# A change to a kernel

A Trainium2 kernel in raw Bass for eight cores. Each change is traced through the code before it is run; then its result is given, and at the end why.

## The kernel

This version passes the check below. Parts that the changes do not touch are left out, as marked.

~~~python
from contextlib import ExitStack
import numpy as np
import concourse.bass as bass
from concourse import mybir
F32 = mybir.dt.float32
F32R = mybir.dt.float32r
BF16 = mybir.dt.bfloat16
U8 = mybir.dt.uint8
I32 = mybir.dt.int32
ACT = mybir.ActivationFunctionType
ALU = mybir.AluOpType
AX = mybir.AxisListType
CORES = 8
P = 128
SQ, SK, D = 256, 512, 128
QT, KT = SQ // P, SK // P
H0, DK = 16, 8
SIDE = 4
# ... lines 19 to 23 left out
GH = H0 // GROUPS
# ... lines 25 to 35 left out
E0, F0 = 8, 512
FC = F0 // P
# ... lines 38 to 40 left out
JOINED = {
    "first": (("X", QT * D), ("ident", P)),
    "keys": (("ctxT", SK), ("wkT", QUADS * P), ("bk", QUADS), ("bklow", QUADS), ("klow", 1)),
    "queries": (("wqT", QUADS * P), ("bq", QUADS), ("bqlow", QUADS), ("qlow", 1)),
    "values": (("CN", KT * D), ("wvT", D), ("bv", 1), ("gx", 1), ("bx", 1)),
    "consts": (("boB", D), ("woT", D), ("sel", SIDE), ("w1c", 3 * TH), ("w2T", TH), ("w3c", P), ("b1c", 1), ("b2c", 1), ("b3c", 1)),
    "late": (("rmsw", 1), ("gwT", E0), ("rank", E0), ("b1t", E0 * FC), ("b2t", D), ("gl", D), ("bl", D), ("gout", D), ("bout", D), ("rw", E1), ("biasB", E1)),
}
LN_EPS, RMS_EPS = 1e-5, 1e-6
# ... lines 50 to 64 left out
    def wait(self, later=0):
        self.eng.wait_ge(self.sem, self.n - later)
    def done(self, ins):
        self.mark(ins)
        self.wait()
# ... lines 70 to 84 left out
def build(nc, dram, out):
    es = ExitStack()
    with es:
# ... lines 88 to 90 left out
        with nc.Block() as block:
# ... lines 92 to 113 left out
            def _(dve):
                st = Steps(dve, s["dve_steps"])
# ... lines 116 to 119 left out
def tensors(nc, es):
    t = {}
    def sb(name, shape, dt=F32):
        a = es.enter_context(nc.sbuf_tensor(name, shape, dt))
        t[name] = a
# ... lines 125 to 127 left out
        sb(name, [P, sum(n for _, n in parts)])
# ... lines 129 to 132 left out
    t["X"] = t["X"].rearrange("p (t d) -> p t d", t=QT)
    t["CN"] = t["CN"].rearrange("p (t d) -> p t d", t=KT)
# ... lines 135 to 137 left out
    t["b2t"] = t["b2t"][0:E0, :]
    t["bqs"] = t["queries"][:, QUADS * P:QUADS * P + 2 * QUADS]
    sb("Xn", [P, QT, D])
    sb("XnT", [P, SQ])
    two("XnTp", [P, SQ], F32R)
    sb("stats", [P, QT, 6])
    sb("mv", [P, QT, 2])
    sb("ystats", [P, QT, 6])
    sb("ymv", [P, QT, 2])
# ... lines 147 to 153 stand in the diff
    t["OT0"] = t["front"][:, 0:QUADS * SQ].rearrange("p (k q) -> p k q", k=QUADS)
    t["masked"] = t["front"][:, 0:NK1].rearrange("p (a k) -> p a k", a=2)
    t["OT"] = [t["front"][:, NK1 + i * SQ:NK1 + (i + 1) * SQ] for i in range(2)]
    for n in ("ksum", "qsum"):
        sb(n, [P, QUADS])
    sb("Q1", [P, QUADS, SQ], F32R)
    sb("K1", [P, QUADS, SK], F32R)
    sb("V0", [P, KT, H0, WIDE])
    sb("prodsel", [P, H0])
    sb("e1all", [P, 4 * QT * SK])
    t["e1"] = [t["e1all"][:, i * QT * SK:(i + 1) * QT * SK].rearrange("p (q k) -> p q k", q=QT) for i in range(NE1ST)]
    t["hT"] = [t["e1all"][:, i * SQ:(i + 1) * SQ] for i in range(2 * FC)]
    t["eA"] = [t["e1all"][:, i * NK1:(i + 1) * NK1].rearrange("p (a k) -> p a k", a=2) for i in range(2)]
    after = 2 * FC * SQ
# ... lines 168 to 170 left out
    sb("e2all", [P, 3 * KT * SQ])
# ... lines 172 to 186 left out
    sb("W1p0", [P, E0, F0], F32R)
    sb("W1p1", [P, E0, F0], F32R)
    t["W1p"] = [t["W1p0"], t["W1p1"]]
    sb("W2", [P, E0, FC, D])
    sb("W1raw", [P, E0, F0])
    n = KT * SQ
    room = [t["e2all"][:, i * n:(i + 1) * n] for i in range(3)]
    room += [t["W2"][:, e:e + 2, :, :].rearrange("p e c d -> p (e c d)") for e in (E0 // 2, E0 // 2 + 2)]
# ... lines 195 to 198 left out
    t["e2"] = [a.rearrange("p (j q) -> p j q", j=KT) for a in room]
    w2flat = t["W2"][:, :, :, :].rearrange("p e c d -> p (e c d)")
    t["eT"] = [a[:, 0:KJ * 2 * SQ].rearrange("p (j h q) -> p j h q", j=KJ, h=2) for a in (t["e2all"], w2flat)]
    two("gwp", [P, E0], F32R)
    for n in ("L", "ex", "base", "key", "k1", "k2", "G"):
        sb(n, [P, QT, E0])
    for n in ("mx", "den", "kmx"):
        sb(n, [P, QT])
    sb("cstats", [P, KT, 6])
    sb("cmv", [P, KT, 2])
    sb("cr1", [P, KT])
    sb("crstd", [P, KT])
# ... lines 211 to 230 left out
    t["QB"], t["Klow"] = (t["W1p"][0][:, :, :].rearrange("p e f -> p (e f)")[:, behind + i * (IC - 1) * SQ:behind + (i + 1) * (IC - 1) * SQ]
                          .rearrange("p (c q) -> p c q", c=IC - 1) for i in range(2))
    low = t["W1p"][1][:, :, :].rearrange("p e f -> p (e f)")
    t["Qlow"] = [low[:, behind + i * (IC - 1) * SQ:behind + (i + 1) * (IC - 1) * SQ].rearrange("p (c q) -> p c q", c=IC - 1) for i in range(2)]
    t["Klowc"] = t["e2all"][:, 0:(IC - 1) * SK].bitcast(F32R).rearrange("p (c k) -> p c k", c=IC - 1)
    up = [w[:, :, :].rearrange("p e f -> p (e f)") for w in t["W1p"]]
    t["upp"] = [[w[:, i * NE1 * D:(i + 1) * NE1 * D] for w in up] for i in range(2)]
    return t
def semaphores(nc, es):
# ... lines 240 to 257 stand in the diff
def load_first(sp, nc, t, s, dram):
    sp.dma_start(t["first"][:, :], dram["first"]).then_inc(s["first_loaded"], 16)
    sp.dma_start(t["values"][:, :], dram["values"]).then_inc(s["values_loaded"], 16)
    sp.dma_start(t["consts"][:, :], dram["consts"]).then_inc(s["consts_loaded"], 16)
    sp.dma_start(t["wqkvraw"], dram["wqkv"]).then_inc(s["wqkv_loaded"], 16)
def load_weights(sp, nc, t, s, dram):
    sp.dma_start(t["maskB"][:, :], dram["mask"].to_broadcast([P, SK // 4])).then_inc(s["mask_loaded"], 16)
    for h in range(2):
        e = slice(h * E0 // 2, (h + 1) * E0 // 2)
        sp.dma_start(t["W1raw"][:, e, :], dram["eW1"][:, e, :]).then_inc((s["up0a_loaded"], s["up0b_loaded"])[h], 16)
    sp.dma_start(t["late"][:, :], dram["late"]).then_inc(s["late_loaded"], 16)
    sp.dma_start(t["W2"][:, 0:E0 // 2, :, :], dram["eW2"][:, 0:E0 // 2, :, :]).then_inc(s["down0a_loaded"], 16)
# ... lines 270 to 274 left out
    sp.wait_ge(s["w1_split"], E0)
# ... lines 276 to 278 left out
    sp.dma_start(t["W2"][:, E0 // 2:E0, :, :], dram["eW2"][:, E0 // 2:E0, :, :]).then_inc(s["down0b_loaded"], 16)
# ... lines 280 to 288 left out
def move_pairs(sp, t, s):
# ... lines 290 to 295 left out
    for pairs, jobs, done in ((slice(1, 2), 2, s["pair1_moved"]), (slice(2, IC), 4, s["pairs_moved"])):
        sp.wait_ge(s["job_dve"], jobs)
# ... lines 298 to 305 left out
def store(sp, nc, t, s, out):
    sp.wait_ge(s["z_added"], NE1)
    sp.dma_start(out.rearrange("(t p) d -> p t d", p=P), t["X"][:, :, :]).then_inc(s["stored"], 16)
    sp.wait_ge(s["stored"], 16)
def root_scale(pool, st, nc, t, var, r1, out, eps, done):
    st.done(nc.gpsimd.tensor_scalar(r1, var, eps, None, ALU.add))
    nc.gpsimd.tensor_tensor(out, r1, t["mhalf"][:, 0:r1.shape[1]], ALU.pow).then_inc(done, 1)
    pool.wait_ge(done, 1)
def router_exps(pool, nc, t, shifted, done):
    pool.wait_ge(shifted, 1)
    nc.gpsimd.tensor_tensor(t["ex"][:, :, :], t["base"][:, :, :], t["ex"][:, :, :], ALU.pow).then_inc(done, 1)
    pool.wait_ge(done, 1)
def split_weights(pool, st, nc, raw, high, low):
    st.done(nc.gpsimd.tensor_copy(high, raw))
    return nc.gpsimd.tensor_tensor(low, raw, high.bitcast(F32), ALU.subtract)
# ... lines 321 to 332 stand in the diff
        pool.wait_ge(s["k_whole"], k)
        nc.gpsimd.tensor_tensor(t["K1"][:, k, :], t["Kf"], t["Kh"][:, k, :].bitcast(F32), ALU.subtract).then_inc(s["k_ready"], 1)
        pool.wait_ge(s["k_ready"], k + 1)
        pool.wait_ge(s["q_whole"], k)
        nc.gpsimd.tensor_tensor(t["Q1"][:, k, :], t["Qf"], t["Qh"][:, k, :].bitcast(F32), ALU.subtract).then_inc(s["q_ready"], 1)
        pool.wait_ge(s["q_ready"], k + 1)
    low_parts(1)
    pool.wait_ge(s["ct_out"], 1)
    split_weights(pool, st, nc, t["LT"][:, 0:SK], t["LTp"][0][:, 0:SK], t["LTp"][1][:, 0:SK]).then_inc(s["lv_ready"], 1)
# ... lines 342 to 349 left out
    pool.wait_ge(s["wqkv_split"], 2)
    low_parts(3)
    pool.wait_ge(s["features"], 1)
    split_weights(pool, st, nc, t["wkvraw"][:, k], t["wkvp"][0][:, k], t["wkvp"][1][:, k]).then_inc(s["wqkv_split"], 1)
    pool.wait_ge(s["wqkv_split"], 3)
    for e in range(E0):
        pool.wait_ge(s["up0a_loaded"] if e < E0 // 2 else s["up0b_loaded"], 16)
        if e == E0 - 1:
# ... lines 358 to 367 stand in the diff
    for i in range(2):
        last = ((i + 1) * NE1 * D - 1) // F0
# ... lines 370 to 384 stand in the diff
            dve.wait_ge(*last_ready)
        st.mark(nc.vector.bn_stats(stats[:, i, :], src[:, i, :]))
    for i in range(tiles):
        st.wait(later=tiles - 1 - i)
        ins = nc.vector.bn_aggr(mv[:, i, :], stats[:, i, :])
    ins.then_inc(done, 1)
def normed(dve, nc, t, out, src, mv, rstd, tiles, scales, done):
    dve.wait_ge(scales, 1)
    for i in range(tiles):
        ins = nc.vector.tensor_scalar(out[:, i, :], src[:, i, :], mv[:, i, 0:1], rstd[:, i:i + 1], ALU.subtract, ALU.mult)
    ins.then_inc(done, 1)
def attention0_tensor(pe, nc, t, s):
    ps = t["ps"]
    def keys(k):
# ... lines 399 to 402 left out
        nc.tensor.matmul(ps[:, K_BANK[k], :], t["wkT"][:, k * P:(k + 1) * P], t["ctxT"], start=True, stop=True).then_inc(s["k_mm"], 1)
    def queries(k):
        if k == 0:
            pe.wait_ge(s["queries_loaded"], 16)
            pe.wait_ge(s["xt_ready"], 1)
        if k >= 2:
            pe.wait_ge(s["k_whole"], k - 1)
        nc.tensor.matmul(ps[:, Q_BANK[k], 0:SQ], t["wqT"][:, k * P:(k + 1) * P], t["XnT"][:, :], start=True, stop=True).then_inc(s["q_mm"], 1)
    def values0():
        pe.wait_ge(s["values_loaded"], 16)
        pe.wait_ge(s["q_whole"], 1)
        for j in range(KT):
            mm = nc.tensor.matmul(ps[:, 5, j * P:(j + 1) * P], t["ctxT"][:, j * P:(j + 1) * P], t["wvT"], start=True, stop=True)
        mm.then_inc(s["v_mm"], 1)
    def context_transpose():
        pe.wait_ge(s["cn_ready"], 1)
        for j in range(KT):
            mm = nc.tensor.transpose(ps[:, 6, j * P:(j + 1) * P], t["CN"][:, j, :], t["ident"])
        mm.then_inc(s["ct_mm"], 1)
    def score1(h):
        base, quad = WIDE * (h % SIDE), h // SIDE
        if h % SIDE == 0:
            pe.wait_ge(s["k_ready"], quad + 1)
            pe.wait_ge(s["q_ready"], quad + 1)
# ... lines 427 to 432 left out
    def maxima_transpose(i):
        pe.wait_ge(s["s1_min"], (i + 1) * GH)
        pe.wait_ge(s["q_whole"], QUADS - 1)
# ... lines 436 to 456 left out
    def score2_free(g):
# ... lines 458 to 460 left out
        before = [x for x in range(g) if s2_banks(x)[0] == b]
        if before:
            pe.wait_ge(s["e2_ready"], before[-1] + 1)
        else:
            pe.wait_ge(s["e1_ready"], H0 if b < 4 else 1)
            pe.wait_ge(s["v_out"], 1)
# ... lines 467 to 471 left out
    def score2(g):
        score2_free(g)
        for j in range(KT):
            mm = score2_tile(g, j)
        mm.then_inc(s["s2_mm"], 1)
    def score2_pair(g):
        score2_free(g)
        score2_free(g + 1)
        for j in range(KT):
            for x in (g, g + 1):
                mm = score2_tile(x, j)
                if j == KT - 1:
                    mm.then_inc(s["s2_mm"], 1)
    def values(k, tiles=range(KT)):
        if tiles[0] == 0:
            pe.wait_ge(s["e2_ready"], SIDE * (k + 1))
            if k == 0:
                pe.wait_ge(s["v_out"], 1)
                pe.wait_ge(s["k_whole"], QUADS - 1)
# ... lines 491 to 494 left out
        for j in tiles:
            for g in range(SIDE):
                h = SIDE * k + g
                mm = nc.tensor.matmul(ps[g * WIDE:(g + 1) * WIDE, values0_bank(k), 0:SQ], t["V0"][:, j, h, :], t["e2"][h % NE2][:, j, :],
                                      start=(j == 0), stop=(j == KT - 1))
        if tiles[-1] == KT - 1:
# ... lines 501 to 519 left out
    pe.wait_ge(s["zeros_set"], 1)
# ... lines 521 to 523 left out
    pe.wait_ge(s["xn_ready"], 1)
    for i in range(QT):
        mm = nc.tensor.transpose(ps[:, 2, i * P:(i + 1) * P], t["Xn"][:, i, :], t["ident"])
    mm.then_inc(s["xt_mm"], 1)
# ... lines 528 to 562 left out
    values(0, range(1, KT))
    score2(g + 3)
    for k in range(1, QUADS - 1):
# ... lines 566 to 573 left out
        values(k, range(1, KT))
# ... lines 575 to 589 left out
    mm.then_inc(s["wo0_mm"], 1)
    keys1(2)
    keys1(3)
NV1 = 2
def context_values1(pe, nc, t, s, j):
    if j == 0:
        pe.wait_ge(s["lv_ready"], 1)
        pe.wait_ge(s["wqkv_split"], 1)
    product(nc, t["ps"][:, v1_bank(j), :], lambda p: t["LTp"][p][:, j * P:(j + 1) * P],
# ... lines 599 to 606 stand in the diff
    act.dma_start(t["queries"][:, :], dram["queries"]).then_inc(s["queries_loaded"], 16)
    def high_keys(k):
        act.wait_ge(s["k_mm"], k + 1)
        nc.scalar.activation(t["Kh"][:, k, :], ps[:, K_BANK[k], :], ACT.Identity, scale=t["klow"],
                             bias=t["bklow"][:, k:k + 1]).then_inc(s["k_high"], 1)
        if k:
            if k > 1:
                act.wait_ge(s["k_ready"], k)
            nc.scalar.activation(t["Kf"], ps[:, K_BANK[k], :], ACT.Identity, bias=t["bk"][:, k:k + 1],
                                 accum_out=t["ksum"][:, k:k + 1]).then_inc(s["k_whole"], 1)
    def high_queries(k):
        act.wait_ge(s["q_mm"], k + 1)
        nc.scalar.activation(t["Qh"][:, k, :], ps[:, Q_BANK[k], 0:SQ], ACT.Identity, scale=t["qlow"],
                             bias=t["bqlow"][:, k:k + 1]).then_inc(s["q_high"], 1)
        if k:
            if k > 1:
# ... lines 623 to 630 stand in the diff
    high_keys(0)
    act.wait_ge(s["bq_ready"], 1)
    high_queries(0)
    def exps1(h):
        act.wait_ge(s["s1_min"], h + 1)
        if h >= NE1ST:
            act.wait_ge(s["e1_used"], h - NE1ST + 1)
        for q in range(QT):
            a = nc.scalar.activation(t["e1"][h % NE1ST][:, q, :], ps[:, 2 * (h % 2) + q, :], ACT.Exp, scale=-1.0,
                                     bias=t["minv"][h // GH][:, h % SIDE, h % GH // SIDE, q:q + 1])
        a.then_inc(s["e1_ready"], 1)
    def exps2(g):
# ... lines 643 to 649 left out
        if g == NE2 - 1:
            act.wait_ge(s["w1_split"], E0)
# ... lines 652 to 654 left out
        nc.scalar.activation(t["e2"][g % NE2][:, :, :].rearrange("p j q -> p (j q)"),
                             ps[:, b:b + 2, :].rearrange("p a b -> p (a b)"), ACT.Exp,
                             scale=t["tscale"][:, c:c + 1]).then_inc(s["e2_ready"], 1)
# ... lines 658 to 660 left out
    def temperature(i):
        act.wait_ge(s["m1_mm"], i + 1)
        nc.scalar.activation(t["h1"][:, :], ps[0:TH, 7, P:P + GH], ACT.Gelu, bias=t["b1c"][:, :]).then_inc(s["g1"], 1)
        act.wait_ge(s["m2_mm"], i + 1)
        nc.scalar.activation(t["h2"][:, :], ps[0:TH, 7, P + 32:P + 32 + GH], ACT.Gelu, bias=t["b2c"][:, :]).then_inc(s["g2"], 1)
    def inverse(i):
        act.wait_ge(s["logt_ready"], i + 1)
        nc.scalar.activation(t["invt"][:, :], t["logt"][:, :], ACT.Exp, scale=-1.0).then_inc(s["invt_ready"], 1)
# ... lines 669 to 671 left out
    for h in range(H0):
        exps1(h)
# ... lines 674 to 678 left out
        if h == V_STEP:
            act.wait_ge(s["v0_set"], 1)
            act.wait_ge(s["v_mm"], 1)
            nc.scalar.copy(t["V0"][:, :, :, 0:DK], ps[:, 5, :].rearrange("p (j h d) -> p j h d", j=KT, h=H0)).then_inc(s["v_out"], 1)
        if h == CT_STEP:
            act.wait_ge(s["values_loaded"], 16)
            act.wait_ge(s["ct_mm"], 1)
            nc.scalar.activation(t["LT"][:, 0:SK], ps[:, 6, :], ACT.Identity, scale=t["gx"], bias=t["bx"]).then_inc(s["ct_out"], 1)
        if h == GH + 1:
            maxima_rows(0)
        if h == GH + 2:
            temperature(0)
        if h == LAG + 1:
            inverse(0)
        if h > LAG:
# ... lines 694 to 711 stand in the diff
    def keys0():
        dve.wait_ge(s["k_high"], 1)
        nc.vector.scalar_tensor_tensor(t["K1"][:, 0, :], ps[:, K_BANK[0], :], t["bk"][:, 0:1], t["Kh"][:, 0, :].bitcast(F32),
                                       ALU.add, ALU.subtract, t["ksum"][:, 0:1]).then_inc(s["k_ready"], 1)
    def queries0():
        dve.wait_ge(s["q_high"], 1)
        nc.vector.scalar_tensor_tensor(t["Q1"][:, 0, :], ps[:, Q_BANK[0], 0:SQ], t["bq"][:, 0:1], t["Qh"][:, 0, :].bitcast(F32),
                                       ALU.add, ALU.subtract, t["qsum"][:, 0:1]).then_inc(s["q_ready"], 1)
    nc.vector.memset(t["zeros"][:, :], 0.0).then_inc(s["zeros_set"], 1)
# ... lines 721 to 727 stand in the diff
    token_stats(dve, st, nc, t["CN"], t["cstats"], t["cmv"], KT, s["c_stats"])
    keys0()
    dve.wait_ge(s["bq_ready"], 1)
    queries0()
    dve.wait_ge(s["c_stats"], 1)
    normed(dve, nc, t, t["CN"], t["CN"], t["cmv"], t["crstd"], KT, s["c_scales"], s["cn_ready"])
    def constants():
        dve.wait_ge(s["consts_loaded"], 16)
        dve.wait_ge(s["xn_ready"], 1)
        st.mark(nc.vector.tensor_tensor(t["X"][:, :, :], t["X"][:, :, :],
                                        t["boB"].rearrange("p (a d) -> p a d", a=1).to_broadcast([P, QT, D]), ALU.add))
        for f, c in enumerate((-1.0 / (SQ * SK), -1.0 / SQ, 1.0 / (SQ * (SK - 1.0) * (SK / 2) ** 2))):
            st.mark(nc.vector.tensor_scalar(t["w1c"][:, f, :], t["w1c"][:, f, :], c, None, ALU.mult))
    def features():
        dve.wait_ge(s["k_ready"], QUADS)
        dve.wait_ge(s["q_ready"], QUADS)
        st.done(nc.vector.tensor_tensor(t["ksum"][:, :], t["ksum"][:, :], t["qsum"][:, :], ALU.mult))
        for i in range(GROUPS):
            ins = nc.vector.tensor_tensor(
                t["prodsel"][:, i * GH:(i + 1) * GH].rearrange("p (g k) -> p g k", g=SIDE),
                t["sel"].rearrange("p (g a) -> p g a", a=1).to_broadcast([P, SIDE, GQ]),
                t["ksum"][:, i * GQ:(i + 1) * GQ].rearrange("p (a k) -> p a k", a=1).to_broadcast([P, SIDE, GQ]), ALU.mult)
        ins.then_inc(s["features"], 1)
    def row_min(h):
        dve.wait_ge(s["s1_mm"], h + 1)
        nc.vector.tensor_reduce(t["minv"][h // GH][:, h % SIDE, h % GH // SIDE, :], ps[:, 2 * (h % 2):2 * (h % 2) + QT, :], AX.X,
                                ALU.min).then_inc(s["s1_min"], 1)
    def variances(i):
# ... lines 756 to 758 left out
        st.mark(nc.vector.tensor_tensor(m, b[:, :, 1], b[:, :, 4], ALU.add))
        st.mark(nc.vector.tensor_tensor(d, b[:, :, 1], b[:, :, 4], ALU.subtract))
        st.mark(nc.vector.tensor_tensor(m2, b[:, :, 2], b[:, :, 5], ALU.add))
        st.wait()
        st.mark(nc.vector.tensor_tensor(dd, d, d, ALU.mult))
        st.mark(nc.vector.reciprocal(r, m))
        st.wait()
        st.mark(nc.vector.scalar_tensor_tensor(v, dd, SK / 4.0, m2, ALU.mult, ALU.add))
        st.mark(nc.vector.tensor_tensor(r2, r, r, ALU.mult))
        st.wait()
        nc.vector.tensor_tensor(t["fvar"][i][:, :], v, r2, ALU.mult).then_inc(s["f_ready"], 1)
    def temperature_log(i):
        dve.wait_ge(s["m3_mm"], i + 1)
        st.done(nc.vector.tensor_scalar(t["logt"][:, :], ps[:, 7, P + 64:P + 64 + GH], t["b3c"][:, :], LOG_T_MIN, ALU.add, ALU.max))
        nc.vector.tensor_scalar(t["logt"][:, :], t["logt"][:, :], LOG_T_MAX, None, ALU.min).then_inc(s["logt_ready"], 1)
    def temperature_scale(i):
        dve.wait_ge(s["invt_ready"], i + 1)
        nc.vector.tensor_scalar(t["tscale"][:, i * GH:(i + 1) * GH], t["invt"][:, :], -0.5 / C0, None,
                                ALU.mult).then_inc(s["t_ready"], 1)
# ... lines 778 to 811 left out
    st.done(nc.vector.reciprocal(t["rz"][:, :, :], o[:, :, :, DK]))
    for q in range(QT):
        ins = nc.vector.tensor_tensor(t["On"][:, q, :].rearrange("p (h d) -> p h d", h=H0), o[:, q, :, 0:DK],
                                      t["rz"][:, q, :].rearrange("p (h a) -> p h a", a=1).to_broadcast([P, H0, DK]), ALU.mult)
    ins.then_inc(s["on_ready"], 1)
    dve.wait_ge(s["wo0_mm"], 1)
    nc.vector.tensor_tensor(t["X"][:, :, :], t["X"][:, :, :], ps[:, 2:2 + QT, 0:P],
                            ALU.add).then_inc(s["x1_ready"], 1)
def experts0_tensor(pe, nc, t, s):
    ps = t["ps"]
    keep_busy(nc, t, 5, 6)
    pe.wait_ge(s["xn1_ready"], 1)
    for i in range(QT):
        mm = nc.tensor.transpose(ps[:, 7, i * P:(i + 1) * P], t["Xn"][:, i, :], t["ident"][:, :])
    mm.then_inc(s["xt1_mm"], 1)
    keep_busy(nc, t, 2, 6)
    pe.wait_ge(s["xt1_high"], 1)
    pe.wait_ge(s["k1_low"], 2)
    def low():
        pe.wait_ge(s["xt1_low"], 1)
    def up(e):
        pe.wait_ge(s["w1_split"], e + 1)
        if e >= 2:
            pe.wait_ge(s["h_out"], (e - 1) * FC)
        for f in range(FC):
            mm = product(nc, ps[:, 2 * (e % 2) + f // 2, (f % 2) * SQ:(f % 2 + 1) * SQ], lambda p: t["W1p"][p][:, e, f * P:(f + 1) * P],
                         lambda p: t["XnTp"][p][:, :], low if e == 0 and f == 0 else None)
            if f % 2:
                mm.then_inc(s["h_mm"], 1)
    def down(e):
        pe.wait_ge(s["down0a_loaded"] if e < E0 // 2 else s["down0b_loaded"], 16)
        pe.wait_ge(s["h_out"], (e + 1) * FC)
# ... lines 844 to 847 left out
        for i in range(QT):
            for f in range(FC):
                mm = nc.tensor.matmul(ps[:, 4 + e % 2, i * P:(i + 1) * P], t["hT"][(e % 2) * FC + f][:, i * P:(i + 1) * P],
                                      t["W2"][:, e, f, :], start=(f == 0), stop=(f == FC - 1))
        mm.then_inc(s["y_mm"], 1)
    up(0)
    pe.wait_ge(s["gw_split"], 1)
    for i in range(QT):
        mm = product(nc, ps[:, 6, i * E0:(i + 1) * E0], lambda p: t["XnTp"][p][:, i * P:(i + 1) * P], lambda p: t["gwp"][p][:, :])
    mm.then_inc(s["l0_mm"], 1)
    for e in range(E0):
        if e + 1 < E0:
            up(e + 1)
        if e == 2:
            pe.wait_ge(s["gates0"], 1)
            for i in range(QT):
                mm = nc.tensor.transpose(ps[0:E0, 7, i * P:(i + 1) * P], t["G"][:, i, :], t["ident"][:, :])
            mm.then_inc(s["gt_mm"], 1)
        if e == 3:
            pe.wait_ge(s["gt_out"], 1)
            for i in range(QT):
                mm = nc.tensor.matmul(ps[:, 6, i * P:(i + 1) * P], t["GT"][:, i * P:(i + 1) * P], t["b2t"][:, :], start=True, stop=True)
            mm.then_inc(s["bias_mm"], 1)
# ... lines 871 to 877 stand in the diff
    for e in range(E0):
        for f in range(FC):
            act.wait_ge(s["h_mm"], (e * FC + f) // 2 + 1)
            if f == 0 and e >= 2:
                act.wait_ge(s["y_mm"], e - 1)
            nc.scalar.activation(t["hT"][(e % 2) * FC + f], ps[:, 2 * (e % 2) + f // 2, (f % 2) * SQ:(f % 2 + 1) * SQ],
                                 ACT.Silu, bias=t["b1t"][:, e * FC + f:e * FC + f + 1]).then_inc(s["h_out"], 1)
        if e == 2:
            act.wait_ge(s["gt_mm"], 1)
            nc.scalar.copy(t["GT"][:, :], ps[0:E0, 7, 0:SQ]).then_inc(s["gt_out"], 1)
def over_experts(a):
    return a[:, :].rearrange("p (t a) -> p t a", a=1).to_broadcast([P, QT, E0])
def over_tiles(a):
    return a[:, :].rearrange("p (a e) -> p a e", a=1).to_broadcast([P, QT, E0])
def first_of_max(st, nc, t, dst, src):
    st.done(nc.vector.tensor_reduce(t["mx"][:, :], src[:, :, :], AX.X, ALU.max))
    st.done(nc.vector.tensor_tensor(t["key"][:, :, :], src[:, :, :], over_experts(t["mx"]), ALU.is_equal))
    st.done(nc.vector.tensor_tensor(t["key"][:, :, :], t["key"][:, :, :], over_tiles(t["rank"]), ALU.mult))
    st.done(nc.vector.tensor_reduce(t["kmx"][:, :], t["key"][:, :, :], AX.X, ALU.max))
    st.done(nc.vector.tensor_tensor(dst[:, :, :], t["key"][:, :, :], over_experts(t["kmx"]), ALU.is_equal))
def router_weights(dve, st, nc, w, wp, done):
    st.done(nc.vector.tensor_copy(wp[0][:, :], w[:, :]))
    nc.vector.tensor_tensor(wp[1][:, :], w[:, :], wp[0][:, :].bitcast(F32), ALU.subtract).then_inc(done, 1)
def experts0_vector(dve, st, nc, t, s):
    ps = t["ps"]
    dve.wait_ge(s["x1_ready"], 1)
    token_stats(dve, st, nc, t["X"], t["stats"], t["mv"], QT, s["x1_stats"])
    def low_keys1(m):
        dve.wait_ge(s["k1_high"], m + 1)
# ... lines 907 to 915 stand in the diff
    nc.vector.scalar_tensor_tensor(t["XnTp"][1][:, :], ps[:, 7, 0:SQ], t["rmsw"][:, :], t["XnTp"][0][:, :].bitcast(F32), ALU.mult,
                                   ALU.subtract).then_inc(s["xt1_low"], 1)
    low_keys1(3)
    router_weights(dve, st, nc, t["gwT"], t["gwp"], s["gw_split"])
    router_weights(dve, st, nc, t["rw"], t["rwp"], s["rw_split"])
    dve.wait_ge(s["l0_mm"], 1)
    st.done(nc.vector.tensor_copy(t["L"][:, :, :].rearrange("p t e -> p (t e)"), ps[:, 6, 0:QT * E0]))
    first_of_max(st, nc, t, t["k1"], t["L"])
    nc.vector.tensor_tensor(t["ex"][:, :, :], t["L"][:, :, :], over_experts(t["mx"]), ALU.subtract).then_inc(s["shifted0"], 1)
    dve.wait_ge(s["exps0"], 1)
    st.done(nc.vector.tensor_reduce(t["den"][:, :], t["ex"][:, :, :], AX.X, ALU.add))
    st.done(nc.vector.reciprocal(t["den"][:, :], t["den"][:, :]))
    nc.vector.tensor_tensor(t["G"][:, :, :], t["k1"][:, :, :], over_experts(t["den"]), ALU.mult).then_inc(s["gates0"], 1)
    dve.wait_ge(s["gates0"], 1)
    for e in range(E0):
        dve.wait_ge(s["y_mm"], e + 1)
        for i in range(QT):
# ... lines 933 to 936 left out
            ins = nc.vector.scalar_tensor_tensor(t["X"][:, i, :], ps[:, 4 + e % 2, i * P:(i + 1) * P], t["G"][:, i, e:e + 1],
                                                 t["X"][:, i, :], ALU.mult, ALU.add)
# ... lines 939 to 941 left out
        if e == 3:
            dve.wait_ge(s["bias_mm"], 1)
            st.wait()
            dve.wait_ge(s["y_added"], e + 1)
            st.done(nc.vector.tensor_tensor(t["X"][:, :, :], t["X"][:, :, :], ps[:, 6, 0:SQ].rearrange("p (t d) -> p t d", t=QT), ALU.add))
        if e == 3:
# ... lines 948 to 950 left out
            nc.vector.tensor_scalar(masked[:, 0:SK], t["maskB"][:, :].bitcast(U8), 0.0, MASKED, ALU.is_equal, ALU.mult).then_inc(s["masked_ready"], 1)
# ... lines 952 to 969 left out
def attention1_tensor(pe, nc, t, s):
    ps = t["ps"]
    pe.wait_ge(s["h_out"], E0 * FC)
    for j in range(NV1, KT):
        context_values1(pe, nc, t, s, j)
    keep_busy(nc, t, 8, 0)
    pe.wait_ge(s["xn2_ready"], 1)
    for i in range(QT):
        mm = nc.tensor.transpose(ps[:, 7, i * P:(i + 1) * P], t["Xn"][:, i, :], t["ident"][:, :])
    mm.then_inc(s["lat_mm"], 1)
    keep_busy(nc, t, 2, 0)
    pe.wait_ge(s["wqkv_split"], 3)
    pe.wait_ge(s["lat_high"], 1)
    def low():
        pe.wait_ge(s["lat_low"], 1)
    def job(n):
        kind, m, bank = JOBS[n]
        if kind == "V":
            pe.wait_ge(s["job_act"], n)
            pe.wait_ge(s["job_dve"], n)
# ... lines 990 to 999 left out
        mm.then_inc(s["job_mm"], 1)
    def low_keys():
        pe.wait_ge(s["job_dve"], 2)
    def score(u):
        h, q = u // QT, u % QT
        r = slice(64 * (h % 2), 64 * (h % 2) + DH)
        if u == 0:
            pe.wait_ge(s["job_act"], 2)
            pe.wait_ge(s["job_dve"], 1)
        if u == 1:
            pe.wait_ge(s["v1_out"], KT)
        if u >= 2:
            pe.wait_ge(s["s_min"], u - 1)
# ... lines 1013 to 1028 left out
        mm.then_inc(s["s_mm"], 1)
    def transposes(u):
        pe.wait_ge(s["e_ready"], u + 1)
        if u:
            pe.wait_ge(s["et_dve"], u)
            pe.wait_ge(s["et_act"], u)
        else:
            pe.wait_ge(s["qlow_ready"], 1)
        for j in range(KJ):
            mm = nc.tensor.transpose(ps[:, 4 + j // 3, (j % 3) * P:(j % 3 + 1) * P], t["eA"][u % 2][:, j // 3, (j % 3) * P:(j % 3 + 1) * P],
                                     t["ident"][:, :])
            if j % 3 == 2:
                mm.then_inc(s["et_mm"], 1)
    def values(c, part):
        if part == 0:
            pe.wait_ge(s["et_dve"], 4 * (c + 1))
            pe.wait_ge(s["et_act"], 4 * (c + 1))
            if c == 0:
                pe.wait_ge(s["job_act"], len(JOBS))
                pe.wait_ge(s["job_dve"], len(JOBS))
            if c == IC - 1:
                pe.wait_ge(s["s_min"], UNITS)
            elif c:
                pe.wait_ge(s["y_added1"], c)
# ... lines 1053 to 1057 left out
        if part == 2:
            mm.then_inc(s["pv1_mm"], 1)
    def project(c):
        if c == 0:
            pe.wait_ge(s["wod_loaded"], 16)
        pe.wait_ge(s["ot_out"], c + 1)
        for r in range(2):
# ... lines 1065 to 1067 left out
            mm.then_inc(s["wo1_mm"], 1)
# ... lines 1069 to 1079 left out
        if u == VALUES_UNIT:
            job(EARLY + 1)
        if u >= 4 and u % 4 and u < UNITS - 1:
            values(u // 4 - 1, u % 4 - 1)
        if u >= 8 and u % 4 == 0:
            project(u // 4 - 2)
    project(IC - 2)
    for part in range(3):
        values(IC - 1, part)
# ... lines 1089 to 1098 stand in the diff
        kind, m, bank = JOBS[n]
        act.wait_ge(s["job_mm"], n + 1)
        if kind == "V":
            ins = nc.scalar.copy(t["V1"][:, KT, :, :], ps[:, bank, :].rearrange("p (h d) -> p h d", h=H1))
        else:
            src, high, _ = job_view(t, n)
            ins = nc.scalar.activation(high, src, ACT.Copy, scale=-1.0 / DH if kind == "Q" else 1.0)
        ins.then_inc(s["job_act"], 1)
    def exps(u):
        act.wait_ge(s["s_min"], u + 1)
        e = t["eA"][u % 2]
        nc.scalar.activation(e, e, ACT.Exp, scale=-1.0, bias=t["mn"][:, u % 2:u % 2 + 1],
                             accum_out=t["den1"][:, u:u + 1]).then_inc(s["e_ready"], 1)
    def output_copy(c):
        act.wait_ge(s["pv1_mm"], c + 1)
        if c >= 2:
            act.wait_ge(s["wo1_mm"], 2 * (c - 1))
        nc.scalar.copy(t["OT"][c % 2], ps[:, values1_bank(c), 0:SQ]).then_inc(s["ot_out"], 1)
# ... lines 1117 to 1122 left out
    for u in range(UNITS):
        c, r, q = u // 4, u // QT % 2, u % QT
        if u >= 8 and u % 4 == 0:
            output_copy(c - 2)
        if u == UNITS - 1:
            output_copy(IC - 2)
        act.wait_ge(s["et_mm"], 2 * u + 2)
        if c >= 2:
            act.wait_ge(s["pv1_mm"], c - 1)
        nc.scalar.copy(t["eT"][c % 2][:, 3:6, r, q * P:(q + 1) * P], ps[:, 5, 0:3 * P].rearrange("p (j q) -> p j q", q=P)).then_inc(s["et_act"], 1)
        if u + 2 < UNITS:
# ... lines 1134 to 1140 stand in the diff
    token_stats(dve, st, nc, t["X"], t["stats"], t["mv"], QT, s["x2_stats"], last_ready=(s["y_added"], E0))
    dve.wait_ge(s["x2_stats"], 1)
# ... lines 1143 to 1149 stand in the diff
    dve.wait_ge(s["lat_high"], 1)
    nc.vector.tensor_tensor(t["LTp"][1][:, SK:NK1], ps[:, 7, 0:SQ], t["LTp"][0][:, SK:NK1].bitcast(F32), ALU.subtract).then_inc(s["lat_low"], 1)
    def job(n):
        kind, m, bank = JOBS[n]
        if kind == "V":
            dve.wait_ge(s["job_mm"], n + 1)
            ins = nc.vector.tensor_copy(t["V1"][:, KT + 1, :, :], ps[:, bank + 1, :].rearrange("p (h d) -> p h d", h=H1))
        else:
            dve.wait_ge(s["job_act"], n + 1)
            src, high, low = job_view(t, n)
            if kind == "Q" and m == 0:
                ins = nc.vector.scalar_tensor_tensor(low[:, 0, :], src[:, 0, :], -1.0 / DH, high[:, 0, :].bitcast(F32), ALU.mult, ALU.subtract)
# ... lines 1162 to 1168 left out
        ins.then_inc(s["job_dve"], 1)
    def low_queries(src, high, pairs, places):
        for r in range(2):
            half = own_half(r)
            ins = nc.vector.scalar_tensor_tensor(t["Qlow"][r][half, places, :], src[half, pairs, :], -1.0 / DH,
                                                 high[half, pairs, :].bitcast(F32), ALU.mult, ALU.subtract)
# ... lines 1175 to 1178 left out
    def row_min(u):
        dve.wait_ge(s["s_mm"], u + 1)
        if u >= 2:
            dve.wait_ge(s["et_mm"], 2 * (u - 1))
        nc.vector.tensor_tensor_reduce(t["eA"][u % 2], ps[:, 2 * (u % 2):2 * (u % 2) + 2, 0:HALFK], t["masked"], 1.0, 3e38, ALU.add,
                                       ALU.min, t["mn"][:, u % 2:u % 2 + 1]).then_inc(s["s_min"], 1)
    def inverse_sums(c):
        dve.wait_ge(s["e_ready"], 4 * (c + 1))
        st.done(nc.vector.reciprocal(t["rz1"][:, 4 * c:4 * c + 4], t["den1"][:, 4 * c:4 * c + 4]))
    def add_heads(c):
        for r in range(2):
            dve.wait_ge(s["wo1_mm"], 2 * c + r + 1)
            for q in range(QT):
                u = 4 * c + r * QT + q
                part, scale = ps[:, project_bank(c) + r, (QT + q) * P:(QT + q + 1) * P], t["rz1"][:, u:u + 1]
                if u < QT:
                    ins = nc.vector.tensor_scalar(t["y"][:, q, :], part, scale, None, ALU.mult)
                else:
                    if r == 0 and q:
                        dve.wait_ge(s["y_added1"], c)
                    else:
                        st.wait(later=r)
                    ins = nc.vector.scalar_tensor_tensor(t["y"][:, q, :], part, scale, t["y"][:, q, :], ALU.mult, ALU.add)
                if r and q:
                    ins.then_inc(s["y_added1"], 1)
# ... lines 1204 to 1214 left out
    for u in range(UNITS):
        c, r, q = u // 4, u // QT % 2, u % QT
        dve.wait_ge(s["et_mm"], 2 * u + 1)
        if c >= 2:
            dve.wait_ge(s["pv1_mm"], c - 1)
        nc.vector.tensor_copy(t["eT"][c % 2][:, 0:3, r, q * P:(q + 1) * P], ps[:, 4, 0:3 * P].rearrange("p (j q) -> p j q", q=P)).then_inc(s["et_dve"], 1)
# ... lines 1221 to 1227 left out
        if u == UNITS - 2:
            st.done(nc.vector.tensor_tensor(t["X"][:, :, :], t["X"][:, :, :],
                                            t["bout"][:, :].rearrange("p (a d) -> p a d", a=1).to_broadcast([P, QT, D]), ALU.add))
            inverse_sums(IC - 2)
    inverse_sums(IC - 1)
    for c in range(IC - 2, IC):
        add_heads(c)
    st.wait()
    token_stats(dve, st, nc, t["y"], t["ystats"], t["ymv"], QT, s["y_stats"], last_ready=(s["y_added1"], IC))
    dve.wait_ge(s["y_stats"], 1)
# ... lines 1238 to 1244 stand in the diff
            st.mark(ins)
    ins.then_inc(s["x3_ready"], 1)
PLACE = [E1, *range(E1)]
NHID = 3
DOWN1_BANKS = (3, 4, 5, 7)
def down1_bank(e):
    return DOWN1_BANKS[e % len(DOWN1_BANKS)]
def up1(t, i, p, e):
    return t["upp"][i][p][:, PLACE[e] * D:(PLACE[e] + 1) * D]
def experts1_tensor(pe, nc, t, s):
    ps = t["ps"]
    keep_busy(nc, t, 26, 3)
    pe.wait_ge(s["xn3_ready"], 1)
    for i in range(QT):
        mm = nc.tensor.transpose(ps[:, 7, i * P:(i + 1) * P], t["Xn"][:, i, :], t["ident"][:, :])
    mm.then_inc(s["xt3_mm"], 1)
# ... lines 1261 to 1263 left out
    pe.wait_ge(s["rw_split"], 1)
    pe.wait_ge(s["xt3_high"], 1)
    def router():
        pe.wait_ge(s["xt3_low"], 1)
        for i in range(QT):
            mm = product(nc, ps[:, 6, i * E1:(i + 1) * E1], lambda p: t["XnTp"][p][:, i * P:(i + 1) * P], lambda p: t["rwp"][p][:, :])
        mm.then_inc(s["l1_mm"], 1)
# ... lines 1271 to 1281 left out
        for i in range(QT):
            mm = nc.tensor.matmul(ps[:, down1_bank(e), i * P:(i + 1) * P], t["hid"][e % NHID][:, i * P:(i + 1) * P], t["wd"][:, PLACE[e], :],
                                  start=True, stop=True)
        mm.then_inc(s["z_mm"], 1)
    up(0)
    up(1)
    for e in range(NE1):
        if e + 2 < NE1:
            up(e + 2)
# ... lines 1291 to 1301 stand in the diff
            act.wait_ge(s["hid_ready"], e - NHID + 1)
        nc.scalar.activation(t["hid"][NHID + e % NHID], ps[:, e % NHID, 0:SQ], ACT.Silu).then_inc(s["silu"], 1)
def experts1_vector(dve, st, nc, t, s):
    ps = t["ps"]
# ... lines 1306 to 1312 stand in the diff
        dve.wait_ge(s["silu"], e + 1)
        if e >= NHID:
            dve.wait_ge(s["z_mm"], e - NHID + 1)
        nc.vector.tensor_tensor(t["hid"][e % NHID], t["hid"][NHID + e % NHID], ps[:, e % NHID, SQ:2 * SQ], ALU.mult).then_inc(s["hid_ready"], 1)
    def add(e):
        dve.wait_ge(s["z_mm"], e + 1)
        if e == 0:
            ins = nc.vector.tensor_tensor(t["X"][:, :, :], t["X"][:, :, :], ps[:, down1_bank(0), 0:SQ].rearrange("p (t d) -> p t d", t=QT), ALU.add)
        else:
            for i in range(QT):
# ... lines 1323 to 1326 left out
                ins = nc.vector.scalar_tensor_tensor(t["X"][:, i, :], ps[:, down1_bank(e), i * P:(i + 1) * P], t["G"][:, i, e - 1:e],
                                                     t["X"][:, i, :], ALU.mult, ALU.add)
# ... lines 1329 to 1331 left out
    dve.wait_ge(s["l1_mm"], 1)
    logits = ps[:, 6, 0:QT * E1].rearrange("p (t e) -> p t e", t=QT)
    st.done(nc.vector.tensor_reduce(t["mx"][:, :], logits, AX.X, ALU.max))
    nc.vector.tensor_tensor(t["ex"][:, :, :], logits, over_experts(t["mx"]), ALU.subtract).then_inc(s["shifted1"], 1)
    dve.wait_ge(s["exps1"], 1)
    st.done(nc.vector.tensor_reduce(t["den"][:, :], t["ex"][:, :, :], AX.X, ALU.add))
    st.done(nc.vector.reciprocal(t["den"][:, :], t["den"][:, :]))
    st.done(nc.vector.tensor_tensor(t["ex"][:, :, :], t["ex"][:, :, :], over_experts(t["den"]), ALU.mult))
    st.done(nc.vector.tensor_tensor(t["L"][:, :, :], t["ex"][:, :, :], over_tiles(t["biasB"]), ALU.add))
    first_of_max(st, nc, t, t["k1"], t["L"])
    hidden(0)
    st.done(nc.vector.scalar_tensor_tensor(t["L"][:, :, :], t["k1"][:, :, :], -3e38, t["L"][:, :, :], ALU.mult, ALU.add))
    first_of_max(st, nc, t, t["k2"], t["L"])
    hidden(1)
    st.done(nc.vector.tensor_tensor(t["k1"][:, :, :], t["k1"][:, :, :], t["k2"][:, :, :], ALU.add))
    st.done(nc.vector.tensor_tensor(t["G"][:, :, :], t["k1"][:, :, :], t["ex"][:, :, :], ALU.mult))
    for e in range(NE1):
        if e + 2 < NE1:
            hidden(e + 2)
        add(e)
def kernel(**inputs):
# ... lines 1353 to 1380 left out
    pieces = {
# ... lines 1382 to 1389 left out
        "rmsw": col("L0_ffn_rms_w"), "gwT": v["L0_ffn_gate_w"].T, "rank": rows(np.arange(E0, 0, -1, dtype=np.float32)),
        "b1t": v["L0_ffn_b1"].reshape(E0 * FC, P).T, "b2t": v["L0_ffn_b2"],
# ... lines 1392 to 1403 left out
    shared = {
# ... lines 1405 to 1407 left out
        "eW2": w(v["L0_ffn_W2"].reshape(E0, FC, P, D).transpose(2, 0, 1, 3)),
# ... lines 1409 to 1412 left out
    for b in range(CORES):
        own = {"X": tiles(v["x"][b]), "CN": tiles(v["ctx_1024"][b]), "ctxT": v["ctx_1024"][b].T}
# ... lines 1415 to 1425 left out
~~~

## The check

Each version is built for the chip and then run in the instruction-level simulator with its race detector on. The run must end, and the outputs must be finite and agree with the reference within bounds. A version can fail by a data race, a semaphore race, a deadlock, NaN or inf, wrong values, a read of memory that it has not written, or a refusal by the build. The simulator fills memory that was never written with NaN and refuses most reads of bytes that still belong to an earlier tile.

## Change 1, to the kernel above

~~~diff
--- before.py
+++ after.py
@@ -147,7 +147,8 @@
     for n in ("rstd", "r1", "yr1", "yrstd"):
         sb(n, [P, QT])
     sb("mhalf", [P, KT])
-    sb("unused", [P, 1])
+    sb("unused", [P, 16])
+    sb("eps", [P, 2])
     sb("zeros", [P, 512], BF16)
     sb("front", [P, NK1 + 2 * SQ])
     t["GT"] = t["front"][0:E0, NK1 + SQ:NK1 + 2 * SQ]
@@ -240,18 +241,18 @@
     names = """
     first_loaded keys_loaded queries_loaded values_loaded consts_loaded late_loaded wqkv_loaded mask_loaded
     up0a_loaded up0b_loaded down0a_loaded down0b_loaded up1_loaded wod_loaded
-    dve_steps pool_steps v0_set zeros_set
-    x_stats x_scales xn_ready xt_mm xt_ready k_mm k_high k_ready q_mm q_high q_ready v_mm v_out bq_ready k_whole q_whole
+    dve_steps pool_steps v0_set zeros_set eps_set
+    x_stats x_root x_scale xn_ready xt_mm xt_ready k_mm k_high k_ready q_mm q_high q_ready v_mm v_out bq_ready k_whole q_whole
     c_stats c_scales cn_ready ct_mm ct_out lv_ready
     s1_mm s1_min e1_ready e1_used max_mm max_out max_rows0 max_rows1 f_ready features m1_mm g1 m2_mm g2 m3_mm
     logt_ready invt_ready t_ready s2_mm e2_ready pv_mm ot0_out ot0_mm on_ready on_mm on_out wo0_mm x1_ready
     v1_mm v1_out k1_mm k1_high k1_low masked_ready wqkv_split
-    x1_stats x1_scales xn1_ready xt1_mm xt1_high xt1_low gw_split l0_mm shifted0 exps0 gates0 gt_mm gt_out bias_mm
+    x1_stats x1_root x1_scale xn1_ready xt1_mm xt1_high xt1_low gw_split l0_mm shifted0 exps0 gates0 gt_mm gt_out bias_mm
     w1_split h_mm h_out y_mm y_added x2_ready
     kc_moved pair1_moved pairs_moved qlow_zeroed qlow_ready
-    x2_stats x2_scales xn2_ready lat_mm lat_high lat_low job_mm job_act job_dve
-    s_mm s_min e_ready et_mm et_dve et_act pv1_mm ot_out wo1_mm y_added1 y_stats y_scales x3_ready
-    x3_stats x3_scales xn3_ready xt3_mm xt3_high xt3_low rw_split l1_mm shifted1 exps1
+    x2_stats x2_root x2_scale xn2_ready lat_mm lat_high lat_low job_mm job_act job_dve
+    s_mm s_min e_ready et_mm et_dve et_act pv1_mm ot_out wo1_mm y_added1 y_stats y_root y_scale x3_ready
+    x3_stats x3_root x3_scale xn3_ready xt3_mm xt3_high xt3_low rw_split l1_mm shifted1 exps1
     up1_split u_mm silu hid_ready z_mm z_added stored
     """.split()
     return {n: es.enter_context(nc.semaphore(n)) for n in names}
@@ -321,12 +322,13 @@
 def gpsimd_program(pool, nc, t, s, dram):
     st = Steps(pool, s["pool_steps"])
     st.done(nc.gpsimd.memset(t["mhalf"][:, :], -0.5))
+    st.done(nc.gpsimd.memset(t["eps"][:, 0:1], LN_EPS))
+    nc.gpsimd.memset(t["eps"][:, 1:2], RMS_EPS * LN_EPS).then_inc(s["eps_set"], 1)
+    pool.wait_ge(s["eps_set"], 1)
     st.done(nc.gpsimd.memset(t["base"][:, :, :], E))
     st.done(nc.gpsimd.memset(t["V0"][:, :, :, DK:WIDE], 0.0))
     nc.gpsimd.memset(t["V0"][:, :, :, DK:DK + 1], 1.0).then_inc(s["v0_set"], 1)
     pool.wait_ge(s["v0_set"], 1)
-    pool.wait_ge(s["x_stats"], 1)
-    root_scale(pool, st, nc, t, t["mv"][:, :, 1], t["r1"][:, :], t["rstd"][:, :], LN_EPS, s["x_scales"])
     pool.wait_ge(s["c_stats"], 1)
     root_scale(pool, st, nc, t, t["cmv"][:, :, 1], t["cr1"][:, :], t["crstd"][:, :], LN_EPS, s["c_scales"])
     def low_parts(k):
@@ -358,10 +360,6 @@
             pool.wait_ge(s["f_ready"], GROUPS)
         split_weights(pool, st, nc, t["W1raw"][:, e, :], t["W1p"][0][:, e, :], t["W1p"][1][:, e, :]).then_inc(s["w1_split"], 1)
         pool.wait_ge(s["w1_split"], e + 1)
-    pool.wait_ge(s["x1_stats"], 1)
-    st.done(nc.gpsimd.tensor_scalar(t["r1"][:, :], t["mv"][:, :, 1], 1.0 + RMS_EPS, RMS_EPS * LN_EPS, ALU.mult, ALU.add))
-    nc.gpsimd.tensor_tensor(t["rstd"][:, :], t["r1"][:, :], t["mhalf"][:, 0:QT], ALU.pow).then_inc(s["x1_scales"], 1)
-    pool.wait_ge(s["x1_scales"], 1)
     router_exps(pool, nc, t, s["shifted0"], s["exps0"])
     pool.wait_ge(s["gates0"], 1)
     pool.wait_ge(s["up1_loaded"], 16)
@@ -370,15 +368,10 @@
         pool.wait_ge(s["h_mm"], (last + 1) * FC // 2)
         split_weights(pool, st, nc, t["up_raw"][i], t["upp"][i][0], t["upp"][i][1]).then_inc(s["up1_split"], 1)
         pool.wait_ge(s["up1_split"], i + 1)
-    pool.wait_ge(s["x2_stats"], 1)
-    root_scale(pool, st, nc, t, t["mv"][:, :, 1], t["r1"][:, :], t["rstd"][:, :], LN_EPS, s["x2_scales"])
+    pool.wait_ge(s["h_mm"], E0 * FC // 2)
     for i in range(2):
         nc.gpsimd.memset(t["Qlow"][i][other_half(i), :, :].bitcast(F32), 0.0).then_inc(s["qlow_zeroed"], 1)
     pool.wait_ge(s["qlow_zeroed"], 2)
-    pool.wait_ge(s["y_stats"], 1)
-    root_scale(pool, st, nc, t, t["ymv"][:, :, 1], t["yr1"][:, :], t["yrstd"][:, :], LN_EPS, s["y_scales"])
-    pool.wait_ge(s["x3_stats"], 1)
-    root_scale(pool, st, nc, t, t["mv"][:, :, 1], t["r1"][:, :], t["rstd"][:, :], LN_EPS, s["x3_scales"])
 def token_stats(dve, st, nc, src, stats, mv, tiles, done, last_ready=None):
     for i in range(tiles):
         if last_ready and i == tiles - 1:
@@ -599,8 +592,14 @@
             lambda p: t["wkvp"][p][:, INNER:2 * INNER]).then_inc(s["v1_mm"], 1)
 def v1_bank(j):
     return 7 if j < NV1 else j
-def load_table(nc, t, function):
-    nc.scalar.activation(t["unused"][:, :], t["mhalf"][:, 0:1], function)
+def load_table(nc, t, function, n):
+    nc.scalar.activation(t["unused"][:, n:n + 1], t["eps"][:, 0:1], function)
+def root(act, nc, t, out, var, stats, done, scale=1.0, eps=0):
+    act.wait_ge(stats, 1)
+    nc.scalar.activation(out[:, :], var, ACT.Sqrt, scale=scale, bias=t["eps"][:, eps:eps + 1]).then_inc(done, 1)
+def inverse_root(dve, nc, out, r, rooted, done):
+    dve.wait_ge(rooted, 1)
+    nc.vector.reciprocal(out[:, :], r[:, :]).then_inc(done, 1)
 def attention0_scalar(act, nc, t, s, dram):
     ps = t["ps"]
     act.dma_start(t["keys"][:, :], dram["keys"]).then_inc(s["keys_loaded"], 16)
@@ -623,8 +622,10 @@
                 act.wait_ge(s["q_ready"], k)
             nc.scalar.activation(t["Qf"], ps[:, Q_BANK[k], 0:SQ], ACT.Identity, bias=t["bq"][:, k:k + 1],
                                  accum_out=t["qsum"][:, k:k + 1]).then_inc(s["q_whole"], 1)
-    act.wait_ge(s["pool_steps"], 1)
-    load_table(nc, t, ACT.Exp)
+    act.wait_ge(s["eps_set"], 1)
+    load_table(nc, t, ACT.Sqrt, 0)
+    root(act, nc, t, t["r1"], t["mv"][:, :, 1], s["x_stats"], s["x_root"])
+    load_table(nc, t, ACT.Exp, 1)
     act.wait_ge(s["xt_mm"], 1)
     nc.scalar.activation(t["XnT"][:, :], ps[:, 2, 0:SQ], ACT.Copy, scale=-C0).then_inc(s["xt_ready"], 1)
     act.wait_ge(s["keys_loaded"], 16)
@@ -694,18 +695,21 @@
             exps2(h - LAG - 1)
         if h == H0 - 1:
             maxima_rows(1)
-    load_table(nc, t, ACT.Gelu)
+    load_table(nc, t, ACT.Gelu, 2)
     temperature(1)
-    load_table(nc, t, ACT.Exp)
+    load_table(nc, t, ACT.Exp, 3)
     for g in range(H0 - LAG - 1, H0):
         exps2(g)
         if g == H0 - LAG:
             inverse(1)
+    load_table(nc, t, ACT.Sqrt, 4)
     high_keys1(0)
     high_keys1(1)
     act.wait_ge(s["on_mm"], 1)
     nc.scalar.copy(t["OnT"][:, :], ps[:, 7, 0:SQ]).then_inc(s["on_out"], 1)
     high_keys1(2)
+    root(act, nc, t, t["r1"], t["mv"][:, :, 1], s["x1_stats"], s["x1_root"], 1.0 + RMS_EPS, 1)
+    load_table(nc, t, ACT.Silu, 5)
     high_keys1(3)
 def attention0_vector(dve, st, nc, t, s):
     ps = t["ps"]
@@ -721,7 +725,8 @@
     dve.wait_ge(s["first_loaded"], 16)
     token_stats(dve, st, nc, t["X"], t["stats"], t["mv"], QT, s["x_stats"])
     dve.wait_ge(s["x_stats"], 1)
-    normed(dve, nc, t, t["Xn"], t["X"], t["mv"], t["rstd"], QT, s["x_scales"], s["xn_ready"])
+    inverse_root(dve, nc, t["rstd"], t["r1"], s["x_root"], s["x_scale"])
+    normed(dve, nc, t, t["Xn"], t["X"], t["mv"], t["rstd"], QT, s["x_scale"], s["xn_ready"])
     dve.wait_ge(s["queries_loaded"], 16)
     nc.vector.tensor_scalar(t["bqs"], t["bqs"], -C0, None, ALU.mult).then_inc(s["bq_ready"], 1)
     dve.wait_ge(s["values_loaded"], 16)
@@ -871,7 +876,6 @@
         down(e)
 def experts0_scalar(act, nc, t, s):
     ps = t["ps"]
-    load_table(nc, t, ACT.Silu)
     act.wait_ge(s["late_loaded"], 16)
     act.wait_ge(s["xt1_mm"], 1)
     nc.scalar.activation(t["XnTp"][0][:, :], ps[:, 7, 0:SQ], ACT.Identity, scale=t["rmsw"][:, :]).then_inc(s["xt1_high"], 1)
@@ -907,9 +911,10 @@
         low = t["Klowc"][:, m - 1, :] if m else t["Kc"][1][:, 0, 0:SK]
         nc.vector.tensor_tensor(low, ps[:, K1_BANK[m], :], t["Kc"][0][:, m, 0:SK].bitcast(F32), ALU.subtract).then_inc(s["k1_low"], 1)
     low_keys1(0)
+    dve.wait_ge(s["x1_stats"], 1)
+    inverse_root(dve, nc, t["rstd"], t["r1"], s["x1_root"], s["x1_scale"])
+    normed(dve, nc, t, t["Xn"], t["X"], t["mv"], t["rstd"], QT, s["x1_scale"], s["xn1_ready"])
     low_keys1(1)
-    dve.wait_ge(s["x1_stats"], 1)
-    normed(dve, nc, t, t["Xn"], t["X"], t["mv"], t["rstd"], QT, s["x1_scales"], s["xn1_ready"])
     low_keys1(2)
     dve.wait_ge(s["late_loaded"], 16)
     dve.wait_ge(s["xt1_high"], 1)
@@ -1089,10 +1094,13 @@
     project(IC - 1)
 def attention1_scalar(act, nc, t, s):
     ps = t["ps"]
-    load_table(nc, t, ACT.Exp)
+    load_table(nc, t, ACT.Sqrt, 6)
     for j in range(NV1, KT):
         act.wait_ge(s["v1_mm"], j + 1)
         nc.scalar.copy(t["V1"][:, j, :, :], ps[:, v1_bank(j), :].rearrange("p (h d) -> p h d", h=H1)).then_inc(s["v1_out"], 1)
+        if j == KT - 2:
+            root(act, nc, t, t["r1"], t["mv"][:, :, 1], s["x2_stats"], s["x2_root"])
+    load_table(nc, t, ACT.Exp, 7)
     act.wait_ge(s["lat_mm"], 1)
     nc.scalar.copy(t["LTp"][0][:, SK:NK1], ps[:, 7, 0:SQ]).then_inc(s["lat_high"], 1)
     def job(n):
@@ -1134,7 +1142,9 @@
             exps(u + 2)
         if u == VALUES_UNIT:
             job(EARLY + 1)
+    load_table(nc, t, ACT.Sqrt, 8)
     output_copy(IC - 1)
+    root(act, nc, t, t["yr1"], t["ymv"][:, :, 1], s["y_stats"], s["y_root"])
 def attention1_vector(dve, st, nc, t, s):
     ps = t["ps"]
     st.wait()
@@ -1143,7 +1153,8 @@
     for i in range(QT):
         st.mark(nc.vector.scalar_tensor_tensor(t["Xn"][:, i, :], t["X"][:, i, :], t["mv"][:, i, 0:1], t["gl"], ALU.subtract, ALU.mult))
     st.wait()
-    dve.wait_ge(s["x2_scales"], 1)
+    inverse_root(dve, nc, t["rstd"], t["r1"], s["x2_root"], s["x2_scale"])
+    dve.wait_ge(s["x2_scale"], 1)
     for i in range(QT):
         ins = nc.vector.scalar_tensor_tensor(t["Xn"][:, i, :], t["Xn"][:, i, :], t["rstd"][:, i:i + 1], t["bl"], ALU.mult, ALU.add)
     ins.then_inc(s["xn2_ready"], 1)
@@ -1238,7 +1249,8 @@
     for q in range(QT):
         st.mark(nc.vector.scalar_tensor_tensor(t["y"][:, q, :], t["y"][:, q, :], t["ymv"][:, q, 0:1], t["gout"], ALU.subtract, ALU.mult))
     st.wait()
-    dve.wait_ge(s["y_scales"], 1)
+    inverse_root(dve, nc, t["yrstd"], t["yr1"], s["y_root"], s["y_scale"])
+    dve.wait_ge(s["y_scale"], 1)
     for q in range(QT):
         ins = nc.vector.scalar_tensor_tensor(t["X"][:, q, :], t["y"][:, q, :], t["yrstd"][:, q:q + 1], t["X"][:, q, :], ALU.mult, ALU.add)
         if q < QT - 1:
@@ -1291,11 +1303,13 @@
         down(e)
 def experts1_scalar(act, nc, t, s):
     ps = t["ps"]
+    root(act, nc, t, t["r1"], t["mv"][:, :, 1], s["x3_stats"], s["x3_root"])
+    load_table(nc, t, ACT.Exp, 9)
     act.wait_ge(s["xt3_mm"], 1)
     nc.scalar.copy(t["XnTp"][0][:, :], ps[:, 7, 0:SQ]).then_inc(s["xt3_high"], 1)
     act.wait_ge(s["shifted1"], 1)
     nc.scalar.activation(t["ex"][:, :, :], t["ex"][:, :, :], ACT.Exp).then_inc(s["exps1"], 1)
-    load_table(nc, t, ACT.Silu)
+    load_table(nc, t, ACT.Silu, 10)
     for e in range(NE1):
         act.wait_ge(s["u_mm"], e + 1)
         if e >= NHID:
@@ -1306,7 +1320,8 @@
     st.wait()
     token_stats(dve, st, nc, t["X"], t["stats"], t["mv"], QT, s["x3_stats"], last_ready=(s["x3_ready"], 1))
     dve.wait_ge(s["x3_stats"], 1)
-    normed(dve, nc, t, t["Xn"], t["X"], t["mv"], t["rstd"], QT, s["x3_scales"], s["xn3_ready"])
+    inverse_root(dve, nc, t["rstd"], t["r1"], s["x3_root"], s["x3_scale"])
+    normed(dve, nc, t, t["Xn"], t["X"], t["mv"], t["rstd"], QT, s["x3_scale"], s["xn3_ready"])
     dve.wait_ge(s["xt3_high"], 1)
     nc.vector.tensor_tensor(t["XnTp"][1][:, :], ps[:, 7, 0:SQ], t["XnTp"][0][:, :].bitcast(F32), ALU.subtract).then_inc(s["xt3_low"], 1)
     def hidden(e):
~~~

### Trace

1. The diff, hunk by hunk.
   - `tensors`: `unused` grows to `[P, 16]`, and `eps` `[P, 2]` is new.
   - `semaphores`: `eps_set` and five `*_root` names are added. `x_scales`, `x1_scales`, `x2_scales`, `y_scales` and `x3_scales` become `*_scale`. `c_scales` stays.
   - Pool start: two memsets of `eps`, and the x root is removed.
   - Pool middle: the x1 root is removed.
   - Pool end: the wait on `x2_stats` becomes `h_mm` >= `E0 * FC // 2`, and the x2, y and x3 roots are removed.
   - Helpers: `load_table` takes a column; `root` (ACT) and `inverse_root` (DVE) are new.
   - `attention0_scalar`: the x root, the x1 root and table loads 0 to 5.
   - `attention0_vector`: the x reciprocal.
   - `experts0_scalar`: the Silu load moves earlier.
   - `experts0_vector`: `low_keys1(1)` moves behind `normed`.
   - `attention1_scalar`: the x2 root sits between two V copies, and the y root comes at the end.
   - `attention1_vector`: the x2 and y reciprocals.
   - `experts1_scalar` and `experts1_vector`: the x3 root, the Exp load and the reciprocal.

2. Is `eps` written before its first read? Pool runs `st.done` on column 0 and then issues column 1 with `then_inc(s["eps_set"], 1)`. Column 0 has completed before column 1 is issued. ACT runs `act.wait_ge(s["eps_set"], 1)` before its first `load_table`, so both columns are present. This removes ACT's dependence on `mhalf`, which only Pool's remaining `c` root reads. `unused` is written at columns 0 to 10 of 16, each once, so it is in bounds and never rewritten. Growth is 68 bytes before padding.

3. Operands. `root` reads `mv[:, :, 1]`, `[P, QT]` = `[128, 2]`, with a `[P, 1]` bias and an immediate scale, and writes `r1` `[128, 2]` in SBUF. The Trainium skill's ScalarE page gives func(scale * in + bias), with bias as a per-partition pointer. x, x2, y and x3 give sqrt(var + 1e-5), and the reciprocal follows. x1 gives sqrt(var * (1 + RMS_EPS) + RMS_EPS * LN_EPS), the same two constants as the removed Pool line. The arguments are positive, so no NaN arises. The parameter `eps=0` selects column 0, and x1 passes 1.

4. The x root. DVE increments `x_stats` on the last `bn_aggr`; ACT waits for 1, writes `r1` and increments `x_root`. DVE waits `x_root` >= 1, writes `rstd` and increments `x_scale`. `normed` begins with `dve.wait_ge(scales, 1)` on `x_scale`, so the same-engine read of the pointer scalar is fenced. Can ACT wait for ever? `x_stats` needs only `first_loaded` from SP, and `eps_set` comes first on Pool. No cycle.

5. Reuse of `r1`, `mv` and `rstd`. Could ACT overwrite `r1` for x1 while DVE still reads the x value? DVE waited on `x_scale`, the completion of that read, before producing `x1_stats`. The same holds for x2 after `x1_scale` and x3 after `x2_scale`. Could DVE overwrite `mv` while ACT reads it? DVE has passed `x_root`, `x1_root` or `x2_root` before the next `token_stats`. y has its own `yr1`, `yrstd` and `ymv`. `rstd` is now written only by DVE, and its earlier readers are on the same queue, with later waits on PE results that descend from `xn_ready`, `xn1_ready` and `xn2_ready`.

6. The x1 root in ACT's order: `high_keys1(0)`, `(1)`, wait `on_mm`, OnT copy, `high_keys1(2)`, root, Silu load, `high_keys1(3)`. `x1_stats` needs `x1_ready`, which DVE raises after `wo0_mm`; PE needs `on_out` for that, and ACT has issued it. DVE raises `x1_stats`, does `low_keys1(0)` on `k1_high` >= 1, then waits `x1_root`. ACT reaches the root after `k1_mm` for key 2, which PE issues after `wo0_mm`. Would `keys1(2)` wait for `k1_low` 2? Its body is left out, so a cycle there is neither shown nor excluded.

7. `low_keys1(1)` now runs after `xn1_ready`. PE may meanwhile transpose into bank 7, an order formerly given by DVE's queue. Is `K1_BANK[1]` bank 7? ACT's copy reads `ps[:, 7, 0:SQ]` after `on_mm`, and `high_keys1(1)` precedes that wait. If key 1 lay in bank 7 before the OnT transpose, the transpose would destroy it before `low_keys1(1)` in the passing code. If it were written after, PE would need `on_out`, which ACT gives only after `high_keys1(1)`: a deadlock in the passing code. So key 1 is not in bank 7. Bank 6 is taken by `keep_busy(nc, t, 5, 6)`, which runs before `xn1_ready` and was never ordered behind `low_keys1(1)` by the printed lines. `up(0)`, on banks 0 and 1, is behind `pe.wait_ge(s["k1_low"], 2)`, and that wait is present. The Trainium skill's PSUM page makes any two engines on one bank and quadrant an error; here the printed waits separate them.

8. `high_keys1(3)` is later, after the root. PE waits `xt1_high`, which follows it on ACT, and `low_keys1(3)` precedes `gw_split`, which PE awaits before any `down`. `xt1_high` needs `xt1_mm`, from `xn1_ready`, which does not need key 3. No cycle.

9. Pool's new wait. `up(e)` increments `h_mm` at f = 1 and 3: 2 after e=0, 8 after e=3, 16 after e=7. `E0 * FC // 2` = 16, so it is reachable and exact. `Qlow` lies in `W1p[1]`, and all eight experts' reads are complete at 16; the earlier writes by the splits are on Pool and waited. `x2_stats` also carried `y_mm` and `y_added`, but the memset touches neither W2 nor X. `router_exps` keeps its own waits. What the left-out lines 211 to 230 place there is not visible.

10. The x2 root. ACT copies V tile j=2, waits `x2_stats`, then copies j=3. `x2_stats` needs `y_added` = 8, hence `y_mm` = 8, and all `h_out` increments precede it on ACT. PE issues `context_values1(3)` without any wait on `v1_out`. `score(1)` needs `v1_out` = KT much later. DVE waits `x2_root` and then `x2_scale` before reading `rstd`. It closes.

11. y and x3. ACT issues `output_copy(IC - 1)` before waiting on `y_stats`; thus `project(IC - 1)`, `add_heads` and `y_stats` can proceed. DVE waits `y_root` and `y_scale`. `x3_stats` depends on DVE work only, and ACT then waits `xt3_mm`, whose path runs through `x3_root`, already given. The Sqrt, Exp and Silu switches sit on the proper sides of their uses.

12. Weighing. Every removed Pool wait has a matching ACT and DVE pair in the printed lines, and every renamed semaphore has both an increment and a wait. The riskiest new access is DVE's late read of key bank 1 beside PE, closed by `pe.wait_ge(s["k1_low"], 2)` and the bank 7 argument. The early zeroing of `Qlow` is closed by `h_mm` at 16. What remains is the left-out body of `keys1` and the left-out placements. The expectation is a version that meets the check.

Verdict before the run: it passes the check (chance of passing: 85 in 100).

### Result

The version passed the check. It also gave the right result on a Trainium2 chip.

## Why change 1 passed

A near version failed with a data race:

~~~text
RaceCondition: Single-core race (core 0)
WRITE(W1p1) without proper synchronization with prior op READ(W1p1) which is PE instruction #368, but this WRITE is only synchronized with PE instructions through #356.
Prior Instruction I-707 :  PE Matmult out=[dt.float32@ps_set+1024:[[4096, 128], [1, 256]]] in=[dt.float32r@XnTp0_set:[[256, 128], [1, 256]], dt.float32r@W1p1_set+2560:[[4096, 128], [1, 128]]] start_tensor_calc=False stop_tensor_calc=False tile_size=(128, 128) tile_position=(0, 0) 
Current Instruction I-209 :  PL Memset wait:S[up1_split]>=2 out=[dt.float32@W1p1_set+264448:[[4096, 64], [1, 768]]] mode=Const constant=0  update:S[qlow_zeroed]++1
~~~

From that version to this one:

~~~diff
--- before.py
+++ after.py
@@ -369,4 +369,5 @@
         split_weights(pool, st, nc, t["up_raw"][i], t["upp"][i][0], t["upp"][i][1]).then_inc(s["up1_split"], 1)
         pool.wait_ge(s["up1_split"], i + 1)
+    pool.wait_ge(s["h_mm"], E0 * FC // 2)
     for i in range(2):
         nc.gpsimd.memset(t["Qlow"][i][other_half(i), :, :].bitcast(F32), 0.0).then_inc(s["qlow_zeroed"], 1)
~~~

The version holds because each root moved from Pool to ACT and DVE keeps a counted chain: `root` waits on the statistics, `inverse_root` waits on the root, and `rstd` is read only after `*_scale`.

The easiest place to break is what the removed Pool wait on `x2_stats` also protected. `Qlow` lies over `W1p[1]`, whose weights PE still reads. `x2_stats` came after `y_added` 8, so after every `up`.

The near version lacked `pool.wait_ge(s["h_mm"], E0 * FC // 2)`. Its memset was held only by `up1_split>=2`. In the message it writes from W1p1_set+264448 = 64 * 4096 + 2304, so columns 2304 to 3071. The PE read begins at column 2560 = 5 * 512, expert 5, f = 0, for 128 columns, inside that range.

The split loop's last wait comes from `last = ((i + 1) * NE1 * D - 1) // F0`. With 2 * NE1 * D = 2304, inferred from the message's offset since the line setting `behind` is left out, `last` is 4 and the wait is `h_mm` 10: experts 0 to 4 only. The missing edge was experts 5 to 7.

`up(e)` adds 2 per expert, so `h_mm` 16 covers the last read; the skill's TensorE page says matmuls complete in program order. The rule comes from the message: a write must be ordered after earlier reads of its bytes. The full version passed on the chip; the near version on a chip is not run.

The trace in hindsight. The cause reached is the real one. Step 9 decided it: it found `Qlow` over `W1p[1]`, counted `h_mm` to 16 after e=7, and saw the new wait cover all eight experts' reads.

Step 6 rested on the left-out body of `keys1`, step 7 on the unprinted `K1_BANK` and `keep_busy` bodies, and step 9 on left-out lines 211 to 230. The pass shows no deadlock through `keys1(2)` and no reported conflict on key 1's bank. The near message supplies the `Qlow` columns that step 9 could not see.

To carry over. When a wait is removed because the work behind it moved to another engine, check which later writes on that queue it also kept behind another engine's reads of overlaid memory, and count whether the remaining or replacing wait reaches the last such read.
